# A change to a kernel

A Trainium2 kernel in raw Bass. Each change is traced through the code before it is run; then its result is given, and at the end why.

## The inputs

From the reference program:

~~~python
kernel_name = 'mk_xattn_ffn_d4_seqx_r8_367e93'
~~~

The reference program's inputs, by name, type and shape:

~~~text
x: float32 [4, 512, 128]
ctx_1024: float32 [4, 77, 128]
mask_BxS2_bf1: bool [4, 77]
mask_Bx1xSxS2_fk1: float32 [4, 1, 512, 77]
mask_BxS2_bk0: bool [4, 77]
L0_xattn_Wq: float32 [128, 128]
L0_xattn_bq: float32 [128]
L0_xattn_Wk: float32 [128, 128]
L0_xattn_bk: float32 [128]
L0_xattn_Wv: float32 [128, 128]
L0_xattn_bv: float32 [128]
L0_xattn_Wo: float32 [128, 128]
L0_xattn_bo: float32 [128]
L0_ffn_Wg: float32 [128, 8]
L0_ffn_gamma: float32 [8, 128]
L0_ffn_beta: float32 [8, 128]
L0_ffn_W1: float32 [8, 128, 512]
L0_ffn_b1: float32 [8, 512]
L0_ffn_W2: float32 [8, 512, 128]
L0_ffn_b2: float32 [8, 128]
L1_xattn_ln_x_g: float32 [128]
L1_xattn_ln_x_b: float32 [128]
L1_xattn_ln_l_g: float32 [128]
L1_xattn_ln_l_b: float32 [128]
L1_xattn_qn_g: float32 [64]
L1_xattn_kn_g: float32 [64]
L1_xattn_Wq: float32 [128, 1024]
L1_xattn_Wkv: float32 [128, 2048]
L1_xattn_Wout: float32 [1024, 128]
L1_xattn_bout: float32 [128]
L1_ffn_router_w: float32 [8, 128]
L1_ffn_actor_w1: float32 [50, 128]
L1_ffn_actor_b1: float32 [50]
L1_ffn_actor_w2: float32 [6, 50]
L1_ffn_actor_b2: float32 [6]
L1_ffn_gate_w: float32 [8, 336, 128]
L1_ffn_up_w: float32 [8, 336, 128]
L1_ffn_down_w: float32 [8, 128, 336]
L2_xattn_wq: float32 [128, 128]
L2_xattn_bq: float32 [128]
L2_xattn_wk: float32 [128, 128]
L2_xattn_bk: float32 [128]
L2_xattn_wv: float32 [128, 128]
L2_xattn_bv: float32 [128]
L2_xattn_wo: float32 [128, 128]
L2_xattn_bo: float32 [128]
L2_ffn_P_w: float32 [64, 128]
L2_ffn_U1: float32 [12, 64]
L2_ffn_U2: float32 [12, 64]
L2_ffn_U3: float32 [12, 64]
L2_ffn_W1: float32 [12, 512, 128]
L2_ffn_W2: float32 [12, 128, 512]
L2_ffn_b2: float32 [12, 128]
L3_xattn_ln_gamma: float32 [128]
L3_xattn_ln_beta: float32 [128]
L3_xattn_Wq: float32 [128, 512]
L3_xattn_Wkv: float32 [128, 1024]
L3_xattn_Wout: float32 [512, 128]
L3_ffn_router_w: float32 [128, 8]
L3_ffn_router_b: float32 [8]
L3_ffn_sw1: float32 [128, 256]
L3_ffn_sb1: float32 [256]
L3_ffn_sw2: float32 [256, 128]
L3_ffn_sb2: float32 [128]
L3_ffn_rw1: float32 [8, 128, 256]
L3_ffn_rb1: float32 [8, 256]
L3_ffn_rw2: float32 [8, 256, 128]
L3_ffn_rb2: float32 [8, 128]
~~~

## The kernel

This version passes the check below. Parts that the changes do not touch are left out, as marked.

~~~python
import math
from collections import namedtuple
from contextlib import ExitStack
import concourse.bass as bass
from concourse import mybir
F32 = mybir.dt.float32
F32R = mybir.dt.float32r
U8 = mybir.dt.uint8
U32 = mybir.dt.uint32
ALU = mybir.AluOpType
ACT = mybir.ActivationFunctionType
AX = mybir.AxisListType
# ... lines 13 to 27 left out
        self.ps = ctx.enter_context(nc.psum_tensor("banks", [P, 8, 512], F32))
# ... lines 29 to 77 left out
def constants(c, norm, fetch):
# ... lines 79 to 83 left out
    with nc.Block() as block:
# ... lines 85 to 117 left out
        def _(act):
# ... lines 119 to 122 left out
            norm.take(act, 0, 1)
            norm.take(act, 1, 2)
# ... lines 125 to 154 left out
class Norm:
    def __init__(self, c, tag, turn, early=3, inner_eps=None, gain=None, shift=None, split=False):
# ... lines 157 to 206 left out
    def turn(self, pe, b, bank):
        pe.wait_ge(self.staged, b + 1)
        for t in range(TPB):
            ins = pe.transpose(self.c.ps[:, bank, t * P:(t + 1) * P], self.stage[:, b % HALVES, t, :], self.c.ident[:])
        ins.then_inc(self.turned, 1)
    def take(self, act, b, bank):
        act.wait_ge(self.turned, b + 1)
        out = self.normT[:, b * SEQ:(b + 1) * SEQ]
        if self.gain is None:
            ins = act.activation(out, self.c.ps[:, bank, :], ACT.Copy)
        else:
            ins = act.activation(out, self.c.ps[:, bank, :], ACT.Identity, bias=self.shift, scale=self.gain)
        ins.then_inc(self.ready, 1)
# ... lines 220 to 231 left out
def cross_attention(c, norm, fetch, nxt, tag, H, D, score_scale, mask):
    nc, ps = c.nc, c.ps
# ... lines 234 to 240 left out
    with ExitStack() as ctx:
# ... lines 242 to 262 left out
        PV, Y, Q = 5, 6, (7, 4)
        if FB == 1:
            K_AT, V_AT, TURN = (0,), Y, 3
# ... lines 266 to 275 left out
        with nc.Block() as block:
# ... lines 277 to 302 left out
            def _(pe):
# ... lines 304 to 331 left out
                def turn(n, i, g):
                    pe.wait_ge(normed, n * 2 + g * 2 // GROUPS + 1)
                    if g >= 2:
                        pe.wait_ge(turn_read, n * GROUPS + g - 1)
                    for a in range(GROUP):
                        h = g * GROUP + a
                        last = pe.transpose(ps[0:KEYS, TURN + g % 2, a * P:(a + 1) * P], prob[:, i, h * KEYS:(h + 1) * KEYS], c.ident[:])
                    last.then_inc(turned, 1)
                def product(n, b, i, g):
                    if g == 0 and i == 0:
                        pe.wait_ge(v_placed, b + 1)
                    pe.wait_ge(turn_read, n * GROUPS + g + 1)
                    for a in range(GROUP):
                        h = g * GROUP + a
                        if FB == 1:
                            last = pe.matmul(ps[a * COLS:(a + 1) * COLS, PV, 0:P], v_now[:, h, :], probT[:, h, :], start=(g == 0), stop=(g == GROUPS - 1))
                        else:
                            last = pe.matmul(ps[h % 2 * D:(h % 2 + 1) * D, PV, h // 2 * P:(h // 2 + 1) * P], v_now[:, h, :], probT[:, h, :], start=True, stop=True)
                    if g == GROUPS - 1:
                        last.then_inc(pv_done, 1)
                def output(n):
                    pe.wait_ge(mixed_ready, n + 1)
                    pe.wait_ge(y_added, n + 1)
                    for j in range(FB):
                        last = pe.matmul(ps[:, Y, 0:P], mixedT[:, j * P:(j + 1) * P], wo[:, j, :], start=(j == 0), stop=(j == FB - 1))
                    last.then_inc(y_done, 1)
                def tile(n, b, i):
                    more = later(n, TPB)
                    project = list(range(FB)) if i == 0 and more else []
# ... lines 361 to 368 left out
                    product(n, b, i, 0)
                    next_queries()
                    for g in range(1, GROUPS):
                        if g + 1 < GROUPS:
                            turn(n, i, g + 1)
                        product(n, b, i, g)
                    if more:
# ... lines 376 to 399 left out
            def _(act):
# ... lines 401 to 442 left out
                norm.take(act, 2, TURN)
                norm.take(act, 3, TURN + 1)
# ... lines 445 to 453 left out
                nxt.norm.take(act, 0, 0)
                nxt.norm.take(act, 1, 1)
            @block.vector
            def _(dve):
# ... lines 458 to 506 left out
                def add(n):
                    dve.wait_ge(y_done, n + 1)
                    x = c.resid[:, bass.ds(n, 1), :].rearrange("p t d -> p (t d)")
                    dve.tensor_tensor(x, ps[:, Y, 0:P], x, ALU.add).then_inc(y_added, 1)
# ... lines 511 to 608 left out
        self.c, self.norm, self.fetch = c, norm, fetch
# ... lines 610 to 625 left out
        c, norm, step = self.c, self.norm, InOrder(dve, self.order)
# ... lines 627 to 636 left out
        c, norm = self.c, self.norm
# ... lines 638 to 716 left out
def experts(c, norm, fetch, nxt, tag, router_kind, kind, R, F):
    nc, ps = c.nc, c.ps
# ... lines 719 to 722 left out
    SLOTS = F if gated else 4
    YBANK = 6 if gated else 4
    func = {"relu": ACT.Relu, "gelu": ACT.Gelu, "swiglu": ACT.Silu}[kind]
    with ExitStack() as ctx:
        route = router_kind(c, ctx, norm, fetch)
        E = route.E
        PAIRS = E // HALVES
# ... lines 730 to 759 left out
        with nc.Block() as block:
# ... lines 761 to 857 left out
            def _(act):
# ... lines 859 to 877 left out
                norm.take(act, 2, 6)
                norm.take(act, 3, 7)
# ... lines 880 to 884 left out
                if nxt is not None:
                    nxt.norm.roots(act, 0, 3)
                    nxt.norm.take(act, 0, 0)
                    nxt.norm.take(act, 1, 1)
# ... lines 889 to 960 left out
def dense_experts(c, norm, fetch, nxt, tag, router_kind, kind, F, lag):
    nc, ps = c.nc, c.ps
# ... lines 963 to 967 left out
    SLOTS, HBANKS, YBANKS, SIDE = lag + 1, 4, (4, 5, 6), 7
    with ExitStack() as ctx:
# ... lines 970 to 987 left out
        def shift_bank(e):
            return YBANKS[1] if e == 0 else SIDE
        def spreads(e):
            return len(range(FIRST + (e - FIRST) % 2, e + 1, 2))
        with nc.Block() as block:
# ... lines 993 to 1037 left out
            def _(pe):
# ... lines 1039 to 1103 left out
                nxt.norm.turn(pe, 0, SIDE)
# ... lines 1105 to 1107 left out
            def _(act):
# ... lines 1109 to 1126 left out
                norm.take(act, 2, 6)
                norm.take(act, 3, 7)
# ... lines 1129 to 1136 left out
                nxt.norm.take(act, 0, SIDE)
                nxt.norm.take(act, 1, YBANKS[(STEPS - 2) % len(YBANKS)])
# ... lines 1139 to 1233 left out
        act.activation(self.work[:, 4, :], self.work[:, 3, :], ACT.Sqrt).then_inc(self.std_ready, 1)
        act.wait_ge(vecs_in, 16)
        act.wait_ge(self.turned, 1)
        act.activation(self.cT[:], self.c.ps[:, 0, 0:BATCH * KEYS], ACT.Identity, bias=self.c.vec("L1_xb"), scale=self.c.vec("L1_xg")).then_inc(self.ready, 1)
    def vector(self, dve, vecs_in):
        step = InOrder(dve, self.order)
        dve.wait_ge(self.ctx_in, 16)
        for b in range(BATCH):
            last = dve.bn_stats(self.stats[:, b, :], self.cx[:, b, :])
        step(last)
        half, gap, spread, var, std, mean = (self.work[:, i, :] for i in range(6))
        dve.tensor_tensor(half, self.stats[:, :, 1], self.stats[:, :, 4], ALU.add)
        dve.tensor_tensor(spread, self.stats[:, :, 2], self.stats[:, :, 5], ALU.add)
        step(dve.tensor_tensor(gap, self.stats[:, :, 1], self.stats[:, :, 4], ALU.subtract))
        dve.tensor_scalar(mean, half, 0.5, None, ALU.mult)
        step(dve.tensor_tensor(gap, gap, gap, ALU.mult))
        step(dve.tensor_scalar(spread, spread, 1.0 / P, NORM_EPS, ALU.mult, ALU.add))
        dve.scalar_tensor_tensor(out=var, in0=gap, scalar=0.25, in1=spread, op0=ALU.mult, op1=ALU.add).then_inc(self.var_ready, 1)
        dve.wait_ge(self.std_ready, 1)
        step(dve.reciprocal(half, std))
        for b in range(BATCH):
            last = dve.tensor_scalar(self.stage[:, b, :], self.cx[:, b, :], mean[:, b:b + 1], half[:, b:b + 1], ALU.subtract, ALU.mult)
        last.then_inc(self.staged, 1)
        dve.memset(self.tiny[:], 1e-30).then_inc(self.prepared, 1)
        dve.scalar_tensor_tensor(out=self.negblock[:], in0=self.c.ident[:, 0:TPB], scalar=-1.0, in1=self.c.ident[:, 64:64 + TPB],
                                 op0=ALU.mult, op1=ALU.subtract).then_inc(self.prepared, 1)
        dve.memset(self.barred[:].bitcast(F32), -1e28).then_inc(self.prepared, 1)
        dve.wait_ge(vecs_in, 16)
        dve.tensor_tensor(self.gains[:], self.c.vec("L1_qg"), self.c.vec("L1_kg"), ALU.mult).then_inc(self.prepared, 1)
        dve.wait_ge(self.keep_in, 32)
        dve.tensor_scalar(self.barredT[:], self.keepT[:], -1.0, 1e30, ALU.add, ALU.mult).then_inc(self.prepared, 1)
        dve.wait_ge(self.prepared, 5)
        dve.tensor_scalar(self.barred[:, :, 0:KEYS], self.keep[:], -1.0, 1e28, ALU.add, ALU.mult)
        dve.tensor_scalar(self.gains[:], self.gains[:], 64 ** -0.5, None, ALU.mult)
        dve.wait_ge(self.ready, 1)
        step(dve.tensor_copy(self.cT_high[:], self.cT[:]))
        step(dve.tensor_tensor(self.cT_low[:], self.cT[:], self.cT_high[:], ALU.subtract))
def latent_attention(c, norm, fetch, nxt, made):
    nc, ps = c.nc, c.ps
    PAIRS, D, CTX = 8, 64, KEYS + 1
    CHUNKS = TPB + 1
    TURNS = PAIRS * BATCH
    KL, Q, NKL, NQL, V4, SUM, Y, MT, KC, NKC, VC = range(11)
    EARLY = [(KC, 0, 4), (VC, 0, 5), (KL, 0, 7), (Q, 0, 6), (NKC, 0, 2), (NKL, 0, 3), (NQL, 0, 4), (KL, 1, 5), (Q, 1, 7),
             (V4, 0, 6), (NKL, 1, 2), (NQL, 1, 3), (MT, 0, 4)]
    SIDES = [(kind, of) for kind, of, _ in EARLY]
    for turn in range(TURNS + 1):
        extra = {0: KC, 1: NKC, 2: VC}.get(turn % BATCH)
        SIDES += [(kind, of) for kind, of, there in (
            (KL, turn + 2, turn + 2 < TURNS), (NKL, turn + 2, turn + 2 < TURNS), (Q, turn + 2, turn + 2 < TURNS), (SUM, turn - 1, turn > 0),
            (NQL, turn + 2, turn + 2 < TURNS), (V4, turn + 1, turn + 1 < TURNS),
            (extra, turn // BATCH + 1, extra is not None and turn // BATCH + 1 < PAIRS and turn < TURNS),
            (MT, turn + 1, turn + 1 < TURNS), (Y, turn - 1, turn > 0)) if there]
    BY_DVE = (KL, Y, MT)
    with ExitStack() as ctx:
        w_first, wv = fetch.tile["first"], fetch.tile["values"]
        w_more, wo = c.sb(ctx, "L1_w_more", [P, PAIRS - 1, 2, P]), c.sb(ctx, "L1_wo", [P, PAIRS, P])
        w_high, w_low = (c.sb(ctx, f"L1_w_{n}", [P, PAIRS, 2, P], F32R) for n in ("high", "low"))
        k_raw, q_raw = c.sb(ctx, "L1_k_raw", [P, 2, SEQ]), c.sb(ctx, "L1_q_raw", [P, SEQ])
        k_sq, q_sq = c.sb(ctx, "L1_k_sq", [P, SEQ]), c.sb(ctx, "L1_q_sq", [P, SEQ])
        k_sq_parts, q_sq_parts = ([c.sb(ctx, f"L1_{x}_sq_{n}", [P, SEQ], F32R) for n in ("high", "low")] for x in "kq")
        pairsum = c.sb(ctx, "L1_pairsum", [P, P], F32R)
        k_inv, q_inv, q_hat = (c.sb(ctx, f"L1_{n}", [P, SEQ]) for n in ("k_inv", "q_inv", "q_hat"))
        k_high, k_low, q_high, q_low = (c.sb(ctx, f"L1_{n}", [P, BATCH, SEQ], F32R) for n in ("k_high", "k_low", "q_high", "q_low"))
        kc_raw, kc_sq, kc_inv = (c.sb(ctx, f"L1_kc_{n}", [P, BATCH * KEYS]) for n in ("raw", "sq", "inv"))
        kc_high, kc_low = (c.sb(ctx, f"L1_kc_{n}", [P, 2, BATCH, CTX], F32R) for n in ("high", "low"))
        v, vc = c.sb(ctx, "L1_v", [P, 2, TPB, P]), c.sb(ctx, "L1_vc", [KEYS, 2, BATCH, P])
        top_tok, top_ctx = c.sb(ctx, "L1_top_tok", [P, 2, TPB]), c.sb(ctx, "L1_top_ctx", [P, 2, TPB])
        lead = c.sb(ctx, "L1_lead", [P, 2, SEQ], F32R)
        probT, total = c.sb(ctx, "L1_probT", [P, CHUNKS, 2, SEQ]), c.sb(ctx, "L1_total", [P, 2, 2, SEQ])
        rsum, mixedT = fetch.tile["rsum"], c.sb(ctx, "L1_mixedT", [P, SEQ])
        w_in, out_in, w_parted, padded = (c.sem(f"L1_{n}") for n in ("w_in", "out_in", "w_parted", "padded"))
        order, act_order, pool_order, bias_added = (c.sem(f"L1_{n}") for n in ("order", "act_order", "pool_order", "bias_added"))
        side_done, dve_read, act_read = (c.sem(f"L1_{n}") for n in ("side_done", "dve_read", "act_read"))
        k_squared, q_squared, kc_squared = (c.sem(f"L1_{n}") for n in ("k_squared", "q_squared", "kc_squared"))
        k_sq_high, q_sq_high, k_sq_parted, q_sq_parted = (c.sem(f"L1_{n}") for n in ("k_sq_high", "q_sq_high", "k_sq_parted", "q_sq_parted"))
        k_inv_ready, q_inv_ready, kc_inv_ready = (c.sem(f"L1_{n}") for n in ("k_inv_ready", "q_inv_ready", "kc_inv_ready"))
        k_scaled, kc_scaled, k_ready, q_high_ready, q_ready, kc_ready = (c.sem(f"L1_{n}") for n in (
            "k_scaled", "kc_scaled", "k_ready", "q_high_ready", "q_ready", "kc_ready"))
        bound_done, bound_read, top_ready = (c.sem(f"L1_{n}") for n in ("bound_done", "bound_read", "top_ready"))
# ... lines 1314 to 1327 stand in the diff
        def wait_read(eng, kind, of):
            eng.wait_ge(dve_read if kind in BY_DVE else act_read, reads(kind, of))
        def wait_side(eng, kind, of):
            eng.wait_ge(side_done, at(kind, of) + 1)
        def rows_of(k):
            return P if k < TPB else KEYS
        with nc.Block() as block:
            @block.sync
            def _(sp):
                weights = c.dram["L1_w"].rearrange("j p w f -> p j w f")
                sp.dma_start(w_more[:], weights[:, 1:, 0:2]).then_inc(w_in, 16)
                sp.dma_start(wo[:], c.dram["L1_wo"].rearrange("j p d -> p j d")).then_inc(out_in, 16)
                nxt.fetch.sync(sp)
            @block.gpsimd
            def _(pool):
                step = InOrder(pool, pool_order)
                pool.memset(kc_high[:, :, :, KEYS:CTX].bitcast(F32), 0.0).then_inc(padded, 1)
                def part_weights(p):
                    w = w_first if p == 0 else w_more[:, p - 1]
                    step(pool.tensor_tensor(w_high[:, p], w, bcast(c.one[:], [2, None]).broadcast_to([P, 2, P]), ALU.mult))
                    pool.tensor_tensor(w_low[:, p], w, w_high[:, p], ALU.subtract).then_inc(w_parted, 1)
                def part_keys(turn):
                    pool.wait_ge(k_scaled, turn + 1)
                    high, raw = k_high[:, turn % BATCH, :], k_raw[:, turn % 2, :]
                    step(pool.tensor_tensor(high, raw, c.one[:].broadcast_to([P, SEQ]), ALU.mult))
                    pool.tensor_tensor(k_low[:, turn % BATCH, :], raw, high, ALU.subtract).then_inc(k_ready, 1)
                def part_context(p):
                    pool.wait_ge(kc_scaled, p + 1)
                    high, low = (x[:, p % 2, :, 0:KEYS] for x in (kc_high, kc_low))
                    raw = kc_raw[:].rearrange("p (b k) -> p b k", b=BATCH)
                    step(pool.tensor_tensor(high, raw, bcast(c.one[:], [BATCH, None]).broadcast_to([P, BATCH, KEYS]), ALU.mult))
                    pool.tensor_tensor(low, raw, high, ALU.subtract).then_inc(kc_ready, 1)
                def add(turn, k):
                    pool.wait_ge(exped, turn * CHUNKS + k + 1)
                    rows = slice(0, rows_of(k))
                    for h in range(2):
                        sums = total[:, turn % 2, h]
                        if k == 1:
                            pool.tensor_tensor(sums, probT[:, 0, h], probT[:, 1, h], ALU.add).then_inc(added[h], 1)
                        else:
                            pool.wait_ge(added[h], turn * TPB + k - 1)
                            pool.tensor_tensor(sums[rows], sums[rows], probT[rows, k, h], ALU.add).then_inc(added[h], 1)
                fetch.wait(pool, "first")
                part_weights(0)
                part_context(0)
                part_keys(0)
                pool.wait_ge(w_in, 16)
                part_keys(1)
                part_weights(1)
                for turn in range(TURNS):
                    add(turn, 1)
                    if turn == 0:
                        norm.wait(pool)
                        pool.tensor_tensor(c.resid[:], c.resid[:], bcast(c.row("L1_bout"), [TILES, None]), ALU.add).then_inc(bias_added, 1)
                    if turn % BATCH == 1 and turn // BATCH + 2 < PAIRS:
                        part_weights(turn // BATCH + 2)
                    add(turn, 2)
                    if turn + 2 < TURNS:
                        part_keys(turn + 2)
                    add(turn, 3)
                    if turn % BATCH == 2 and turn // BATCH + 1 < PAIRS:
                        part_context(turn // BATCH + 1)
                    add(turn, 4)
            @block.tensor
            def _(pe):
                def project(out, p, kind, tokens):
                    return split_product(pe, out, (w_high[:, p, kind, :], w_low[:, p, kind, :]), tokens)
                def halves(out, ones_of, moving):
                    for h in range(2):
                        last = pe.matmul(out[HEAD[h]], ones_of(h), moving(h), start=True, stop=True)
                    return last
                def sum_squares(out, parts):
                    high, low = parts
                    pe.matmul(out, pairsum[:], low[:], start=True, stop=False)
                    return pe.matmul(out, pairsum[:], high[:], start=False, stop=True)
# ... lines 1403 to 1409 stand in the diff
                        if 2 <= of < BATCH:
                            norm.wait_parts(pe, of)
                        if b == 0 and p > 0:
                            pe.wait_ge(w_parted, p + 1)
                        last = project(out, p, 1, norm.parts(b * SEQ, (b + 1) * SEQ))
                    elif kind == Q:
                        last = project(out, p, 0, norm.parts(b * SEQ, (b + 1) * SEQ))
                    elif kind == NKL:
                        pe.wait_ge(k_sq_parted, of + 1)
                        last = sum_squares(out, k_sq_parts)
                    elif kind == NQL:
                        pe.wait_ge(q_sq_parted, of + 1)
                        last = sum_squares(out, q_sq_parts)
                    elif kind == V4:
                        for k in range(TPB):
                            for h in range(2):
                                t = b * SEQ + k * P + h * D
                                last = pe.matmul(out[HEAD[h], k * P:(k + 1) * P], c.normT[:, t:t + D], wv[:, p, :], start=True, stop=True)
                    elif kind == SUM:
                        for h in range(2):
                            pe.wait_ge(added[h], of * TPB + TPB)
                        last = halves(out, lambda h: made.all_one[:], lambda h: total[:, of % 2, h, :])
                    elif kind == Y:
                        pe.wait_ge(mixed_ready, of + 1)
                        for t in range(TPB):
                            for h in range(2):
                                last = pe.matmul(out[HEAD[h], t * P:(t + 1) * P], mixedT[:, t * P + h * D:t * P + h * D + D], wo[:, p, :], start=True, stop=True)
                    elif kind == MT:
                        pe.wait_ge(top_ready, of + 1)
                        last = pe.transpose(out[:, 0:P], made.top_wide[:], c.ident[:])
                    elif kind == KC:
                        pe.wait_ge(w_parted, of + 1)
                        last = project(out[:, 0:BATCH * KEYS], of, 1, (made.cT_high[:], made.cT_low[:]))
                    elif kind == NKC:
                        pe.wait_ge(kc_squared, of + 1)
                        last = halves(out[:, 0:BATCH * KEYS], lambda h: c.pairsum[:, HEAD[h]], lambda h: kc_sq[:])
                    else:
                        for a in range(BATCH):
                            last = pe.matmul(out[0:KEYS, a * P:(a + 1) * P], made.cT[:, a * KEYS:(a + 1) * KEYS], wv[:, of, :], start=True, stop=True)
                    last.then_inc(side_done, 1)
                def bound(turn, k, banks=4):
                    p, b = turn // BATCH, turn % BATCH
# ... lines 1452 to 1457 stand in the diff
                        for h in range(2):
                            last = pe.matmul(ps[:, banks + h, :], q_high[HEAD[h], b, k * P:(k + 1) * P], k_high[HEAD[h], b, :], start=True, stop=True)
                    else:
                        pe.wait_ge(kc_ready, p + 1)
                        for h in range(2):
                            pe.matmul(ps[:, banks + h, 0:TPB * CTX].rearrange("p (t k) -> p t k", t=TPB), made.ones[HEAD[h], :],
                                      bcast(made.barred[HEAD[h], b, :], [TPB, None]), start=True, stop=False)
                        for t in range(TPB):
                            for h in range(2):
                                last = pe.matmul(ps[:, banks + h, t * CTX:(t + 1) * CTX], q_high[HEAD[h], b, t * P:(t + 1) * P], kc_high[HEAD[h], p % 2, b, :],
                                                 start=False, stop=t == TPB - 1)
                    last.then_inc(bound_done, 1)
                def scores(turn, k):
                    n, p, b = turn * CHUNKS + k, turn // BATCH, turn % BATCH
                    slot, rows = n % 2 * 2, rows_of(k)
                    if n >= 2:
                        pe.wait_ge(exped, n - 1)
                    if k < TPB:
                        high, low = (x[:, b, k * P:(k + 1) * P] for x in (k_high, k_low))
                    else:
                        high, low = (x[:, p % 2, b, 0:KEYS] for x in (kc_high, kc_low))
                    to = [ps[0:rows, slot + h, :] for h in range(2)]
                    for h in range(2):
                        pe.matmul(to[h], low[HEAD[h]], q_high[HEAD[h], b, :], start=True, stop=False)
                    if k == 0:
                        pe.wait_ge(q_ready, turn + 1)
                    for h in range(2):
                        pe.matmul(to[h], high[HEAD[h]], q_low[HEAD[h], b, :], start=False, stop=False)
                    for h in range(2):
                        pe.matmul(to[h], high[HEAD[h]], q_high[HEAD[h], b, :], start=False, stop=False)
                    if k == 0:
                        wait_read(pe, MT, turn)
                    for h in range(2):
                        last = pe.matmul(to[h], made.ones[HEAD[h], 0:rows], lead[HEAD[h], turn % 2, :], start=False, stop=True)
                    last.then_inc(scored, 1)
                def product(turn, k):
                    p, b = turn // BATCH, turn % BATCH
                    pe.wait_ge(exped, turn * CHUNKS + k + 1)
                    if k == 0 and turn > 0:
                        pe.wait_ge(mixed_ready, turn)
                    for h in range(2):
                        if k < TPB:
                            last = pe.matmul(O[HEAD[h]], v[:, turn % 2, k, HEAD[h]], probT[:, k, h, :], start=(k == 0), stop=False)
                        else:
                            last = pe.matmul(O[HEAD[h]], vc[:, p % 2, b, HEAD[h]], probT[0:KEYS, k, h, :], start=False, stop=True)
                    last.then_inc(pv_done, 1)
                use_side(KC, 0)
                fetch.wait(pe, "values")
                use_side(VC, 0)
                norm.wait_parts(pe, 0)
                use_side(KL, 0)
                use_side(Q, 0)
                use_side(NKC, 0)
                use_side(NKL, 0)
                wait_read(pe, KC, 0)
                use_side(NQL, 0)
                norm.wait_parts(pe, 1)
                wait_read(pe, VC, 0)
                use_side(KL, 1)
                wait_read(pe, KL, 0)
                use_side(Q, 1)
                norm.turn(pe, 2, 0)
                norm.turn(pe, 3, 1)
                wait_read(pe, Q, 0)
                use_side(V4, 0)
                wait_read(pe, NKC, 0)
                use_side(NKL, 1)
                wait_read(pe, NKL, 0)
                use_side(NQL, 1)
                wait_read(pe, NQL, 0)
                wait_read(pe, KL, 1)
                pe.wait_ge(padded, 1)
                bound(0, 0)
                norm.wait(pe)
                pe.wait_ge(out_in, 16)
                bound(0, 1, 0)
                bound(0, 2)
                pe.wait_ge(bound_read, 2)
                bound(0, 3, 0)
                bound(0, 4)
                wait_read(pe, Q, 1)
                use_side(MT, 0)
                wait_read(pe, V4, 0)
                wait_read(pe, NQL, 1)
                pe.wait_ge(bound_read, 4)
                for turn in range(TURNS):
                    more, much = turn + 1 < TURNS, turn + 2 < TURNS
                    p, b = turn // BATCH, turn % BATCH
                    scores(turn, 0)
                    if much:
                        use_side(KL, turn + 2)
                    if more:
                        bound(turn + 1, 0)
                    if turn > 0:
                        product(turn - 1, 2)
                    scores(turn, 1)
                    if more:
                        bound(turn + 1, 1)
                    if much:
                        use_side(NKL, turn + 2)
                    if turn > 0:
                        product(turn - 1, 3)
                    if much:
                        use_side(Q, turn + 2)
                    scores(turn, 2)
                    if more:
                        bound(turn + 1, 2)
                    if turn > 0:
                        use_side(SUM, turn - 1)
                        product(turn - 1, 4)
                    if much:
                        use_side(NQL, turn + 2)
                    if more:
                        bound(turn + 1, 3)
# ... lines 1572 to 1592 stand in the diff
            def _(act):
                norm.roots(act, norm.early, BATCH)
                act.preload_act_table_set("natural_log_exp_and_others")
                step = InOrder(act, act_order)
                def square_keys(turn):
                    wait_read(act, KL, turn)
                    act.activation(k_sq[:], k_raw[:, turn % 2, :], ACT.Square).then_inc(k_squared, 1)
                    act.activation(k_sq_parts[0][:], k_raw[:, turn % 2, :], ACT.Square).then_inc(k_sq_high, 1)
                def square_queries(turn):
                    wait_side(act, Q, turn)
                    if turn > 0:
                        act.wait_ge(q_high_ready, turn)
                    act.activation(q_sq[:], side(Q, turn), ACT.Square).then_inc(q_squared, 1)
                    act.activation(q_raw[:], side(Q, turn), ACT.Identity, scale=made.gains[:]).then_inc(act_read, 1)
                    act.wait_ge(q_squared, turn + 1)
                    act.activation(q_sq_parts[0][:], q_sq[:], ACT.Copy).then_inc(q_sq_high, 1)
                def take_context(p):
                    wait_side(act, KC, p)
                    if p > 0:
                        act.wait_ge(kc_ready, p)
                    act.activation(kc_raw[:], side(KC, p)[:, 0:BATCH * KEYS], ACT.Copy).then_inc(act_read, 1)
                    wait_read(act, KC, p)
                    act.activation(kc_sq[:], kc_raw[:], ACT.Square).then_inc(kc_squared, 1)
                def invert(kind, of, inv, ready):
                    wait_side(act, kind, of)
                    act.activation(inv[:], side(kind, of)[:, 0:inv.shape[1]], ACT.Ln, scale=1.0 / D, bias=made.tiny[:]).then_inc(act_read, 1)
                    wait_read(act, kind, of)
                    act.activation(inv[:], inv[:], ACT.Exp, scale=-0.5).then_inc(ready, 1)
                def invert_keys(turn):
                    if turn > 0:
                        act.wait_ge(k_scaled, turn)
                    invert(NKL, turn, k_inv, k_inv_ready)
                def invert_queries(turn):
                    if turn > 0:
                        act.wait_ge(q_ready, turn)
                    invert(NQL, turn, q_inv, q_inv_ready)
                def invert_sum(turn):
                    wait_side(act, SUM, turn)
                    act.activation(rsum[:], side(SUM, turn), ACT.Ln).then_inc(act_read, 1)
                    wait_read(act, SUM, turn)
                    act.activation(rsum[:], rsum[:], ACT.Exp, scale=-1.0).then_inc(rsum_ready, 1)
                def take_v(turn):
                    wait_side(act, V4, turn)
                    act.activation(v[:, turn % 2].rearrange("p k f -> p (k f)"), side(V4, turn), ACT.Copy).then_inc(act_read, 1)
                def take_vc(p):
                    wait_side(act, VC, p)
                    act.activation(vc[:, p % 2].rearrange("p b f -> p (b f)"), side(VC, p)[0:KEYS], ACT.Copy).then_inc(act_read, 1)
                def exps(turn, k):
                    n = turn * CHUNKS + k
                    slot, rows = n % 2 * 2, slice(0, rows_of(k))
                    act.wait_ge(scored, n + 1)
                    if turn > 0:
                        act.wait_ge(pv_done, n - CHUNKS + 1)
                        act.wait_ge(added[1], (turn - 1) * TPB + max(k, 1))
                    if k < TPB:
                        act.activation(probT[:, k], ps[:, slot:slot + 2, :], ACT.Exp).then_inc(exped, 1)
                    else:
                        act.activation(probT[rows, k], ps[rows, slot:slot + 2, :], ACT.Exp, bias=made.barredT[:, turn % BATCH:turn % BATCH + 1]).then_inc(exped, 1)
                take_context(0)
                take_vc(0)
                square_keys(0)
                square_queries(0)
                invert(NKC, 0, kc_inv, kc_inv_ready)
                invert_keys(0)
                invert_queries(0)
                square_keys(1)
                square_queries(1)
                norm.take(act, 2, 0)
                norm.take(act, 3, 1)
                take_v(0)
                invert_keys(1)
                invert_queries(1)
                for turn in range(TURNS):
                    more, much = turn + 1 < TURNS, turn + 2 < TURNS
                    p, b = turn // BATCH, turn % BATCH
                    exps(turn, 0)
                    if much:
                        square_keys(turn + 2)
                    exps(turn, 1)
                    if much:
                        invert_keys(turn + 2)
                        square_queries(turn + 2)
                    exps(turn, 2)
                    if turn > 0:
                        invert_sum(turn - 1)
                    if much:
                        invert_queries(turn + 2)
                    exps(turn, 3)
                    if more:
                        take_v(turn + 1)
                    if p + 1 < PAIRS:
                        if b == 0:
                            take_context(p + 1)
                        if b == 1:
                            invert(NKC, p + 1, kc_inv, kc_inv_ready)
                        if b == 2:
                            take_vc(p + 1)
                    exps(turn, 4)
# ... lines 1691 to 1698 stand in the diff
                def read_bound(turn, k, banks=4):
                    dve.wait_ge(bound_done, turn * CHUNKS + k + 1)
                    if k < TPB:
                        dve.tensor_reduce(top_tok[:, :, k:k + 1].rearrange("p h k -> p (h k)"), ps[:, banks:banks + 2, :], AX.X, ALU.max).then_inc(bound_read, 1)
                    else:
                        dve.tensor_reduce(top_ctx[:], ps[:, banks:banks + 2, 0:TPB * CTX].rearrange("p h (t k) -> p h t k", t=TPB), AX.X, ALU.max).then_inc(bound_read, 1)
                        dve.wait_ge(bound_read, turn * CHUNKS + CHUNKS)
                        dve.tensor_tensor(made.top_wide[:].rearrange("p (h t) -> p h t", h=2)[:, :, 0:TPB], top_tok[:], top_ctx[:], ALU.max).then_inc(top_ready, 1)
                def take_lead(turn):
                    wait_side(dve, MT, turn)
                    dve.tensor_tensor(lead[:, turn % 2, :].rearrange("p (t q) -> p t q", t=TPB), bcast(side(MT, turn)[:, 0:P], [TPB, None]),
                                      bcast(made.negblock[:], [None, P]), ALU.mult).then_inc(dve_read, 1)
                def take_keys(turn):
                    wait_side(dve, KL, turn)
                    dve.tensor_copy(k_raw[:, turn % 2, :], side(KL, turn)).then_inc(dve_read, 1)
                def part_squares(turn, whole, parts, squared, high, parted):
                    dve.wait_ge(squared, turn + 1)
                    dve.wait_ge(high, turn + 1)
                    dve.tensor_tensor(parts[1][:], whole[:], parts[0][:], ALU.subtract).then_inc(parted, 1)
                def part_key_squares(turn):
                    part_squares(turn, k_sq, k_sq_parts, k_squared, k_sq_high, k_sq_parted)
                def part_query_squares(turn):
                    part_squares(turn, q_sq, q_sq_parts, q_squared, q_sq_high, q_sq_parted)
                def scale_keys(turn):
                    dve.wait_ge(k_inv_ready, turn + 1)
                    x = k_raw[:, turn % 2, :]
                    dve.scalar_tensor_tensor(out=x, in0=k_inv[:], scalar=1e8, in1=x, op0=ALU.min, op1=ALU.mult).then_inc(k_scaled, 1)
                def scale_context(p):
                    dve.wait_ge(kc_inv_ready, p + 1)
                    dve.scalar_tensor_tensor(out=kc_raw[:], in0=kc_inv[:], scalar=1e8, in1=kc_raw[:], op0=ALU.min, op1=ALU.mult).then_inc(kc_scaled, 1)
                def high_queries(turn):
                    wait_read(dve, Q, turn)
                    dve.wait_ge(q_inv_ready, turn + 1)
                    step(dve.scalar_tensor_tensor(out=q_hat[:], in0=q_inv[:], scalar=1e8, in1=q_raw[:], op0=ALU.min, op1=ALU.mult))
                    dve.tensor_copy(q_high[:, turn % BATCH, :], q_hat[:]).then_inc(q_high_ready, 1)
                def low_queries(turn):
                    b = turn % BATCH
                    dve.wait_ge(q_high_ready, turn + 1)
                    dve.tensor_tensor(q_low[:, b, :], q_hat[:], q_high[:, b, :], ALU.subtract).then_inc(q_ready, 1)
                def mix(turn):
                    dve.wait_ge(rsum_ready, turn + 1)
                    dve.wait_ge(pv_done, turn * CHUNKS + CHUNKS)
                    dve.tensor_tensor(mixedT[:], O, rsum[:], ALU.mult).then_inc(mixed_ready, 1)
                def add_result(turn):
                    wait_side(dve, Y, turn)
                    b = turn % BATCH
                    x = c.resid[:, b * TPB:(b + 1) * TPB, :]
                    dve.tensor_tensor(x, side(Y, turn).rearrange("p (t d) -> p t d", t=TPB), x, ALU.add).then_inc(dve_read, 1)
                norm.part(dve, 0)
                norm.moments(dve, norm.early, BATCH)
                norm.part(dve, 1)
                take_keys(0)
                step(dve.tensor_copy(pairsum[:], c.pairsum[:]))
                part_key_squares(0)
                part_query_squares(0)
                norm.scales(dve, norm.early, BATCH)
                scale_context(0)
                scale_keys(0)
                take_keys(1)
                norm.normalise(dve, 2)
                norm.normalise(dve, 3)
                high_queries(0)
                low_queries(0)
                part_key_squares(1)
                part_query_squares(1)
                scale_keys(1)
                read_bound(0, 0)
                read_bound(0, 1, 0)
                read_bound(0, 2)
                read_bound(0, 3, 0)
                read_bound(0, 4)
                take_lead(0)
                high_queries(1)
                low_queries(1)
                norm.part(dve, 2)
                for turn in range(TURNS):
                    more, much = turn + 1 < TURNS, turn + 2 < TURNS
                    if much:
                        take_keys(turn + 2)
                    if more:
# ... lines 1779 to 1781 left out
                    if more:
# ... lines 1783 to 1785 left out
                    if more:
# ... lines 1787 to 1791 left out
                    if more:
# ... lines 1793 to 1798 left out
                    if more:
# ... lines 1800 to 1808 left out
                    if turn == TURNS - 2:
                        wait_read(dve, Y, turn - 1)
# ... lines 1811 to 1814 left out
                mix(TURNS - 1)
                add_result(TURNS - 1)
                wait_read(dve, Y, TURNS - 1)
def mixture_addressed(c, norm, fetch, nxt):
    nc, ps, tag = c.nc, c.ps, "L2f"
# ... lines 1820 to 1824 left out
    with ExitStack() as ctx:
# ... lines 1826 to 1851 left out
        SIDE = 6
        def turned_block(n):
            return ps[:, TURN + n % 2, :].rearrange("p (f t) -> p f t", f=FB)
        with nc.Block() as block:
# ... lines 1856 to 1903 left out
            def _(pe):
# ... lines 1905 to 1919 left out
                def turn(n):
                    pe.wait_ge(gelu_ready, n + 1)
                    if n >= 2:
                        pe.wait_ge(turn_read, n - 1)
                    for f in range(FB):
                        last = pe.transpose(ps[:, TURN + n % 2, f * P:(f + 1) * P], hid[:, n, f * P:(f + 1) * P], c.ident[:])
                    last.then_inc(turned, 1)
# ... lines 1927 to 1933 left out
                for n in range(TILES):
                    if n in turn_weights:
# ... lines 1936 to 1938 left out
                        for t in range(TPB):
                            last = pe.transpose(ps[0:L, SIDE + b % 2, t * P:(t + 1) * P], weight[:, 2, b * TPB + t, :], c.ident[:])
# ... lines 1941 to 1943 left out
                for n in range(TILES):
                    if n in multiply_biases:
# ... lines 1946 to 1949 left out
                        for t in range(TPB):
                            last = pe.matmul(ps[:, SIDE + b % 2, t * P:(t + 1) * P], weightT[:, (b * TPB + t) * P:(b * TPB + t + 1) * P], b2[:], start=True, stop=True)
# ... lines 1952 to 1971 left out
            def _(act):
                norm.roots(act, norm.early, BATCH)
                for b in range(BATCH):
                    if b == 2:
                        norm.take(act, 2, 6)
                        norm.take(act, 3, 7)
# ... lines 1978 to 1982 left out
                for b in range(BATCH):
                    act.wait_ge(wT_done, b + 1)
                    act.activation(weightT[:, b * SEQ:(b + 1) * SEQ], ps[0:L, SIDE + b % 2, :], ACT.Copy).then_inc(wT_ready, 1)
# ... lines 1986 to 1996 left out
                nxt.norm.take(act, 0, TURN)
                nxt.norm.take(act, 1, TURN + 1)
            @block.vector
            def _(dve):
# ... lines 2001 to 2066 left out
                for n in range(TILES):
                    if n in multiply_biases:
# ... lines 2069 to 2071 left out
                        dve.tensor_tensor(x, ps[:, SIDE + b % 2, :].rearrange("p (t d) -> p t d", t=TPB), x, ALU.add).then_inc(b2_added, 1)
# ... lines 2073 to 2159 left out
def laid_out(i):
# ... lines 2161 to 2176 left out
    packed = lambda w, b, *more: np.concatenate([w, b.reshape(len(b), -1, P).transpose(0, 2, 1), *(m[:, :, None] for m in more)], 2)
# ... lines 2178 to 2216 left out
~~~

## The check

Each version is built for the chip and then run in the instruction-level simulator with its race detector on. The run must end, and the outputs must be finite and agree with the reference within bounds. A version can fail by a data race, a semaphore race, a deadlock, NaN or inf, wrong values, a read of memory that it has not written, or a refusal by the build. The simulator fills memory that was never written with NaN and refuses most reads of bytes that still belong to an earlier tile.

## Change 1, to the kernel above

~~~diff
--- before.py
+++ after.py
@@ -1314,14 +1314,14 @@
         scored, exped, pv_done, rsum_ready, mixed_ready = (c.sem(f"L1_{n}") for n in ("scored", "exped", "pv_done", "rsum_ready", "mixed_ready"))
         added = c.pair("L1_added")
         HEAD = [slice(0, D), slice(D, 2 * D)]
-        O, SIDE, TOPS = ps[:, 6, :], 7, 4
+        O, SIDE, IN_BOUNDS = ps[:, 6, :], 7, {MT: 4, Y: 5}
         def at(kind, of):
             return SIDES.index((kind, of))
         def side(kind, of):
             n = at(kind, of)
-            return ps[:, TOPS if kind == MT else EARLY[n][2] if n < len(EARLY) else SIDE, :]
+            return ps[:, IN_BOUNDS[kind] if kind in IN_BOUNDS else EARLY[n][2] if n < len(EARLY) else SIDE, :]
         def last_beside(n):
-            return next(x for x in reversed(SIDES[:n]) if x[0] != MT)
+            return next(x for x in reversed(SIDES[:n]) if x[0] not in IN_BOUNDS)
         def reads(kind, of):
             n = at(kind, of)
             return sum((k in BY_DVE) == (kind in BY_DVE) for k, _ in SIDES[:n + 1])
@@ -1403,7 +1403,7 @@
                 def use_side(kind, of):
                     out = side(kind, of)
                     n = at(kind, of)
-                    if n >= len(EARLY) and kind != MT:
+                    if n >= len(EARLY) and kind not in IN_BOUNDS:
                         wait_read(pe, *last_beside(n))
                     p, b = of // BATCH, of % BATCH
                     if kind == KL:
@@ -1452,6 +1452,8 @@
                     if k == 0:
                         pe.wait_ge(k_ready, turn + 1)
                         pe.wait_ge(q_high_ready, turn + 1)
+                        if turn >= 2:
+                            wait_read(pe, Y, turn - 2)
                     if banks == 4 and turn + k > 0:
                         pe.wait_ge(bound_read, turn * CHUNKS + k - (turn == 0))
                     if k < TPB:
@@ -1572,21 +1574,21 @@
                     scores(turn, 3)
                     if more:
                         use_side(V4, turn + 1)
-                        bound(turn + 1, 4)
                     product(turn, 0)
                     if p + 1 < PAIRS and b < BATCH - 1:
                         use_side((KC, NKC, VC)[b], p + 1)
+                    if more:
+                        bound(turn + 1, 4)
                     scores(turn, 4)
+                    product(turn, 1)
                     if more:
                         use_side(MT, turn + 1)
-                    product(turn, 1)
                     if turn > 0:
                         use_side(Y, turn - 1)
                 for k in (2, 3, 4):
                     product(TURNS - 1, k)
-                pe.wait_ge(bound_read, TURNS * CHUNKS)
-                nxt.norm.turn(pe, 0, 4)
-                nxt.norm.turn(pe, 1, 5)
+                nxt.norm.turn(pe, 0, 0)
+                nxt.norm.turn(pe, 1, 1)
                 use_side(SUM, TURNS - 1)
                 use_side(Y, TURNS - 1)
             @block.scalar
@@ -1691,8 +1693,8 @@
                 nxt.norm.roots(act, 0, 2)
                 act.preload_act_table_set("natural_log_exp_and_others")
                 invert_sum(TURNS - 1)
-                nxt.norm.take(act, 0, 4)
-                nxt.norm.take(act, 1, 5)
+                nxt.norm.take(act, 0, 0)
+                nxt.norm.take(act, 1, 1)
             @block.vector
             def _(dve):
                 step = InOrder(dve, order)
~~~

### Trace

1. The hunks, in diff order.
 - 1314: `TOPS` becomes `IN_BOUNDS = {MT: 4, Y: 5}`. Y moves from PSUM bank 7 to bank 5, and `last_beside` skips Y as well as MT.
 - 1403: `use_side` no longer makes Y wait for the read of the product before it in bank 7.
 - 1452: `bound(turn, 0)` gains `wait_read(pe, Y, turn - 2)` on `dve_read` when `turn >= 2`.
 - 1572: `bound(turn + 1, 4)` moves behind `product(turn, 0)` and the context side product; `use_side(MT, turn + 1)` moves behind `product(turn, 1)`. The wait on `bound_read` in the tail is removed, and the next norm's transposes go to banks 0 and 1 instead of 4 and 5.
 - 1691: the ACT takes follow to banks 0 and 1.

2. First hunk, bank 5. `side(Y, of)` is `ps[:, 5, :]`, 512 columns, and bounds write `ps[:, banks + h, :]` with banks = 4, so h = 1 is bank 5. Does Y overwrite an unread bound? In turn t with `more`, PE runs `bound(t+1, 4)`, then `use_side(MT, t+1)`, which has `pe.wait_ge(top_ready, of + 1)`, that is t+2. `top_ready` follows `dve.wait_ge(bound_read, turn * CHUNKS + CHUNKS)`, so both banks have been read by the reduce of chunk 4. `use_side(Y, t-1)` comes after that on PE. The bound-before-Y direction closes on the MT wait.

3. `last_beside` now names the last product actually in bank 7. For KL(2), index 13, `SIDES[:13]` ends with MT(0), preceded by (NQL, 1). With Y skipped, KL(t+2) at the start of a turn waits for the last non-MT, non-Y entry of the previous turn: V4 or the context product. Those are ACT reads, so `wait_read` takes `act_read`. The bank-7 chain stays whole.

4. Third hunk: does the added wait name a Y that PE has already issued? The callers matter. Inside the loop, turn t:
 - `scores(turn, 0)`
 - `if much: use_side(KL, turn + 2)`
 - `if more: bound(turn + 1, 0)`
 - ... at the bottom, `if turn > 0: use_side(Y, turn - 1)`.

 In the call `bound(turn + 1, 0)` the parameter is t+1, so the wait is for Y(t+1-2) = Y(t-1). Y(t-1) is the product issued at the bottom of that same turn t, later in the PE stream.
 - t = 0: parameter 1, no wait. Nothing issues Y either.
 - t = 1: parameter 2, wait for Y(0). Y(0) is issued at the bottom of turn 1, behind this wait.
 - t = 2 would wait for Y(1), issued at the bottom of turn 2; the same shape in the middle and up to t = 30.

 The Y already issued when `bound(t+1, 0)` comes up is Y(t-2), parameter minus 3.

5. The wait is on a count, so the number must be tested: could other reads bring `dve_read` up to it? `reads(Y, 0)` counts entries of `BY_DVE = (KL, Y, MT)` in SIDES up to Y(0).
 - EARLY: KL(0), KL(1), MT(0): 3.
 - turn 0: KL(2), MT(1): 5. Y(-1) is not there (`turn > 0`).
 - turn 1: KL(3), MT(2), Y(0): 8.

 So PE waits for `dve_read >= 8`.

6. Which of the eight can happen with PE at that point? Each printed increment of `dve_read` sits in `take_lead`, `take_keys` or `add_result`, each behind `wait_side`, that is `side_done >= at + 1`. Only PE increments `side_done`, in `use_side`.
 - EARLY is 13 products. Turn 0 gives KL(2), NKL(2), Q(2), NQL(2), V4(1), KC(1), MT(1): 7, total 20.
 - Turn 1 before `bound(2, 0)`: KL(3), total 21.

 MT(2) has index 27 in SIDES (KL 20, NKL 21, Q 22, SUM 23, NQL 24, V4 25, NKC 26, MT 27, Y 28), so `take_lead(2)` needs `side_done` 28 and `add_result(0)` needs 29. With `side_done` held at 21, at most KL(0..3), MT(0), MT(1) can be read: `dve_read` is at most 6, short of 8.

7. Is the missing part independent of this PE stream? MT(2) needs `top_ready` 3, which needs the reduces of `bound(2, 0..4)`, and the first of these is the instruction held. Y(0) needs `mixed_ready` 1, which needs `pv_done` 5; `product(0, 2)` to `product(0, 4)` also stand behind the held instruction in turn 1. PE waits for products that only PE can issue afterwards. The Trainium skill states that each engine has its own instruction stream and synchronizes only through semaphores; its reordering on TensorE is only a pull-ahead of weight loads, and it keeps matmuls in program order. Nothing lets Y(0) past the wait.

8. The middle of the DVE loop is left out. It does not decide the matter: whichever order it calls the printed helpers in, those that raise `dve_read` from 6 to 8 need `side_done` of 28 and 29.

9. Is a fault met earlier, in turn 0? `bound(1, 0)` skips the new wait. `bound(1, 4)` waits for `bound_read` 9, the reads of (0,0..4) and (1,0..3), all of bounds already issued; between it and the old place stand only `product(0, 0)`, which waits for `exped` 1, and KC(1), which waits for V4(1)'s read. `scores(0, 4)` waits for `exped` 3. MT(1) then waits for `top_ready` 2, after `bound(1, 4)` was issued. The printed PE lines set no cycle in turn 0, and no Y touches bank 5 yet.

10. The tail. Global score index 159 uses slot 2, 158 uses banks 0 and 1. `product(TURNS - 1, 4)` waits for `exped` 160, so the exps have read banks 0 to 3 before `nxt.norm.turn(pe, 0, 0)`. ACT takes the same banks. This closes.

11. Weighing. The banks and the tail hold as far as printed. The added wait in `bound` is one turn too early for the Y it names: in turn 1 PE stops at `dve_read >= 8` with a ceiling of 6, on every schedule. ACT then starves for `scored`, and DVE too waits for work that PE holds back. The forecast is a deadlock at `bound(2, 0)`.

Verdict before the run: it deadlocks (chance of passing: 2 in 100).

### Result

The version deadlocked.

~~~text
DeadlockException: Deadlock detected!
simulate(): machine quiescent with 10 timeline(s) still parked — deadlock:
  Core 0: PE waits for DVE, DVE waits for PE.
  The program has branches, so an instruction said to be still to come may never run.
  Core 0: PE is stuck at I-4640 (EventSemaphore, just before kernel.py:1461): L1_dve_read (Sem197) is 6 and must be >= 8. DVE I-10444 (TensorTensor, kernel.py:1711) would add 1, but comes 16 instructions after I-10416, where DVE is stuck; 89 more instructions would add to it.
  Core 0: DVE is stuck at I-10416 (TensorReduce, kernel.py:1704): L1_bound_done (Sem215) is 10 and must be >= 11. PE I-4642 (Matmult, kernel.py:1461) would add 1, but comes 2 instructions after I-4640, where PE is stuck; 149 more instructions would add to it.
  Core 0: ACT is stuck at I-8847 (EventSemaphore, just before kernel.py:1650): L1_scored (Sem218) is 6 and must be >= 7. PE I-4654 (Matmult, kernel.py:1493) would add 1, but comes 12 instructions after I-4640, where PE is stuck; 153 more instructions would add to it.
  Core 0: PL is stuck at I-3693 (TensorTensor, kernel.py:1366): L1_exped (Sem219) is 6 and must be >= 7. ACT I-884
~~~

## Trying a fix

Steps 4 to 7 found it: L1_dve_read is 6, must be 8, because bound(2, 0) awaits Y(0), issued later. PE's use order makes parameter minus 3 the newest issued Y, so guard and index must both become 3; the bank 5 protection stays. The printed message ends cut off.

~~~diff
--- before.py
+++ after.py
@@ -1453,6 +1453,6 @@
                         pe.wait_ge(k_ready, turn + 1)
                         pe.wait_ge(q_high_ready, turn + 1)
-                        if turn >= 2:
-                            wait_read(pe, Y, turn - 2)
+                        if turn >= 3:
+                            wait_read(pe, Y, turn - 3)
                     if banks == 4 and turn + k > 0:
                         pe.wait_ge(bound_read, turn * CHUNKS + k - (turn == 0))
~~~

In loop turn t, bound(t + 1, 0) now waits for Y(t - 2), issued at the bottom of turn t - 1. Before the change, KL(t + 2) waited for that same read at nearly the same place. Y(30) and Y(31) rely on mixed_ready. The main risk is the left-out DVE order: product(t, 0) now waits for mix(t - 1) before bound(t + 1, 4), and would deadlock if DVE reads that bound first. Chance of passing: 88 in 100.

The patched version passed the check.

The run confirms that the new wait completes and that the moved lines hold together; it was not run on a chip. The patch cures the fault and gives up no part of the change, though no hunk was tested alone. "Before the change, KL(t + 2) waited for that same read" fails at t = 30, where no KL exists and SUM(29) held that wait. The reliance on `mixed_ready` rests on left-out DVE lines.

## Why change 1 failed

The deciding rule comes from the code: a wait placed in a stream ahead of the only work that can satisfy it never ends. Before the change Y lay in bank 7, and the wait in `use_side` held the next product there until Y had been read; that wait named a product already issued. A chip would hang too: the Trainium skill's page on debugging hangs lists unsatisfiable semaphore waits as a cause. This was not run on a chip.

The trace in hindsight. The forecast of a deadlock was right, and steps 4 to 7 decided it. One sentence of step 3 is too wide: for KL(2), `last_beside` names NQL(1), which EARLY puts in bank 3, not in bank 7; its `act_read` count also covers Q(1), the last early product in bank 7, so the step's conclusion holds. Step 8 touched left-out DVE loop lines but argued from the `side_done` thresholds, so nothing hangs on them. The result bears out step 9, since PE got through turn 0 and stopped in turn 1. The patched version keeps the bank moves, the bank-7 chain and the tail of steps 2, 3 and 10, and it passes, so the simulator found no fault in them.

To carry over. When a software-pipelined loop gains a wait inside a helper that is called with a shifted index, substitute the caller's index and check that the producer named stands earlier in the same engine's stream, then compare the wait's count with the largest value reachable there.
